# A change to a kernel

A Trainium2 kernel in raw Bass. Each change is traced through the code before it is run; then its result is given, and at the end why.

## The inputs

From the reference program:

~~~python
kernel_name = 'mk_gnn_preln_d1_gnn_r8_2806d4'
_drawn_inputs = setup_inputs
def setup_inputs(seed: int=0):
    np.random.seed(seed)
    _w = jnp.asarray
    def _rec_inputs():
        import jax
        import jax.numpy as jnp
        _gk = jax.random.key(seed)
        x = -0.000202 + 1 * jax.random.normal(jax.random.fold_in(_gk, 1), (12500, 64), jnp.float32)
        src = jax.random.randint(jax.random.fold_in(_gk, 2), (400000,), 0, 12500, jnp.int32)
        dst = jax.random.randint(jax.random.fold_in(_gk, 3), (400000,), 0, 12500, jnp.int32)
        _o = jnp.argsort(dst, stable=True)
        src = src[_o]
        dst = dst[_o]
        return (x, src, dst)
    x, src, dst = _rec_inputs()
    def _L0_gnn_setup():
        import jax, jax.numpy as jnp
        import numpy as np
        N_NODES = 12500
        N_EDGES = 200000
        IN_CH = 64
        OUT_CH = 64
        key = jax.random.key(seed)
        k1, k2, k3, k4 = jax.random.split(key, 4)
        x = jax.random.normal(k1, (N_NODES, IN_CH), dtype=jnp.float32)
        edge_index = jax.random.randint(k2, (2, N_EDGES), 0, N_NODES, dtype=jnp.int64)
        W1 = jax.random.normal(k3, (2 * IN_CH, OUT_CH), dtype=jnp.float32) * (1.0 / np.sqrt(2 * IN_CH))
        b1 = jnp.zeros((OUT_CH,), dtype=jnp.float32)
        W2 = jax.random.normal(k4, (OUT_CH, OUT_CH), dtype=jnp.float32) * (1.0 / np.sqrt(OUT_CH))
        b2 = jnp.zeros((OUT_CH,), dtype=jnp.float32)
        return {'x': x, 'edge_index': edge_index, 'W1': W1, 'b1': b1, 'W2': W2, 'b2': b2}
    _L0_gnn_all = _L0_gnn_setup()
    _L0_gnn_in = {k: v for k, v in _L0_gnn_all.items() if k in ('W1', 'b1', 'W2', 'b2')}
    del _L0_gnn_all
    return {'x': x, 'src': src, 'dst': dst, 'L0_gnn_W1': _L0_gnn_in['W1'], 'L0_gnn_b1': _L0_gnn_in['b1'], 'L0_gnn_W2': _L0_gnn_in['W2'], 'L0_gnn_b2': _L0_gnn_in['b2']}
def setup_inputs(seed=0):
    import zlib
    import numpy as np
    out = dict(_drawn_inputs(seed))
    spreads = {'L0_gnn_b1': (0.0, 0.1), 'L0_gnn_b2': (0.0, 0.1)}
    factors = {}
    for name, (base, spread) in spreads.items():
        noise = np.random.default_rng([zlib.crc32(name.encode()), seed]).standard_normal(out[name].shape)
        drawn = base * np.exp(spread * noise) if base else spread * noise
        out[name] = jnp.asarray(drawn.astype(out[name].dtype))
    for name, factor in factors.items():
        out[name] = (out[name] * factor).astype(out[name].dtype)
    return out
~~~

## The kernel

This version passes the check below. Parts that the changes do not touch are left out, as marked.

~~~python
from contextlib import ExitStack
import concourse.bass as bass
from concourse import mybir
F32 = mybir.dt.float32
BF16 = mybir.dt.bfloat16
FP16 = mybir.dt.float16
I32 = mybir.dt.int32
ALU = mybir.AluOpType
ACT = mybir.ActivationFunctionType
AX_X = mybir.AxisListType.X
FLT_MAX = 3.4028234663852886e38
EPS = 1e-5
P = 128
def edge_conv(nc, x, src, dst, W1, b1, W2, b2, out):
    N, C = x.shape
    E = src.shape[0]
    TILES = E // P
    CHUNK = 12
    RING = 18
    CHUNKS = TILES // CHUNK
    TAIL = TILES - CHUNKS * CHUNK
    assert E == P * TILES and 0 < TAIL <= 8 and TAIL % 2 == 1
    W = CHUNK * C
    GROUP = 8
    GROUPS = (CHUNK + GROUP - 1) // GROUP
    NP = 125
    NJ = N // NP
    SPARE = 96
    SPRAY = 112
    assert NP * NJ == N
    PIECES, PJ = 5, NJ // 5
    BLOCK = 160
    SAMPLES = E // BLOCK
    SCOLS = SAMPLES // NP
    SHALF = SCOLS // 2
    TO_WHOLE = 1.5 * (1 << 23)
    assert SCOLS * NP == SAMPLES
    BLK_RING = 28
    BATCH = 10
    SEARCHES = NJ + 1
    AE_RING = 2
    ZW = 2500
    ZEROS = TILES * C // ZW
    assert ZEROS * ZW == TILES * C
    ZQ = 4
    assert ZEROS % ZQ == 0
    OUT_OF_RANGE = float(1 << 22)
    OCTET = 8
    PAGES = -(-N // (OCTET * P))
    PARTS = 3
    QUARTER = 32
    assert N - (PAGES - 1) * OCTET * P <= OCTET * QUARTER and PARTS * QUARTER <= P
    KEYS_AHEAD, MATCH_AHEAD, PICK_AHEAD, CHOOSE_AHEAD = 5, 4, 3, 2
    FREE = 2
    PRESET_AT = 5
    PREFIX = 14
    FIRST_PICK = PICK_AHEAD
    def picks_in(c):
        return FIRST_PICK <= c < CHUNKS
    def pick_number(c):
        return c - FIRST_PICK
    def picks_below(c):
        return max(0, min(c, CHUNKS) - FIRST_PICK)
    def gathered_tiles(c):
        return (CHUNK - 1 if picks_in(c) else CHUNK) if c < CHUNKS else TAIL
    def gathered_count(c):
        return 16 * sum(gathered_tiles(d) for d in range(c % RING, c + 1, RING))
    BATCHED = 13
    BATCHES = -(-(CHUNKS + 1) // BATCHED)
    SRC_RING = 3
    SPLIT_AHEAD, FLAGS_AHEAD = KEYS_AHEAD + 2, 4
    MARKS = 2 * BATCHED
    assert CHUNKS % BATCHED == 0
    PAGES_FIRST = PAGES // 2 + 1
    with ExitStack() as ctx:
        def sb(name, shape, dt=F32):
            return ctx.enter_context(nc.sbuf_tensor(name, shape, dt))
        def psum(name, shape, dt=F32):
            return ctx.enter_context(nc.psum_tensor(name, shape, dt))
        def sem(name):
            return ctx.enter_context(nc.semaphore(name))
        a_table = nc.dram_tensor("a_table", [N, C], F32).ap()
        b_table = nc.dram_tensor("b_table", [N, C], F32).ap()
        a_edges = nc.dram_tensor("a_edges", [E, C], F32).ap()
        states = nc.dram_tensor("states", [E, C], F32).ap()
        rows = sb("rows", [P, RING, W])
        a_fill = sb("a_fill", [P, AE_RING, W])
        state = sb("state", [P, 2, W])
        zt = sb("zt", [P, GROUPS, 512])
        src_idx = sb("src_idx", [P, SRC_RING, BATCHED, CHUNK], I32)
        same = sb("same", [P, TILES])
        keep = sb("keep", [P, 2, 2, BATCHED * CHUNK])
        dst_all = sb("dst_all", [P, TILES + 1], I32)
        shared = sb("shared", [P, PAGES * PARTS * OCTET * C // 2])
# ... lines 95 to 99 left out
        a_rows = sb("a_rows", [P, NJ, C])
# ... lines 101 to 110 left out
        b2_rows = sb("b2_rows", [P, C])
        dst_rows = rows[:, 0:5, :].rearrange("p s w -> p (s w)").bitcast(I32)[:, 0:SCOLS * BLOCK]
        smp_i = dst_rows.rearrange("p (m k) -> p m k", k=BLOCK)[:, :, 0]
        smp = sb("smp", [P, 4, SCOLS])
# ... lines 115 to 120 left out
        column = marks[:, 2, :, 0:SEARCHES]
        ones_b = sb("ones_b", [P, SEARCHES], BF16)
        nid_i = sb("nid_i", [P, SEARCHES], I32)
        nid_half = sb("nid_half", [P, SEARCHES])
        blk = sb("blk", [P, SEARCHES])
        blk_idx = sb("blk_idx", [P, SEARCHES], I32)
        below = sb("below", [P, SEARCHES])
        first = sb("first", [P, SEARCHES])
        empty = sb("empty", [P, NJ])
        first_idx = sb("first_idx", [P, NJ], I32)
        last_idx = sb("last_idx", [P, NJ], I32)
        tmp_n = sb("tmp_n", [P, NJ])
        stat = sb("stat", [P, PIECES, 5, PJ])
        eps = sb("eps", [P, 1])
        lane = sb("lane", [P, 12])
        lane_i = sb("lane_i", [P, 2], I32)
        diag = sb("diag", [P, 2, P])
        caps = sb("caps", [C, 2, P])
        carry = sb("carry", [C, P])
        carry_cap = sb("carry_cap", [C, P])
        head = sb("head", [P, C])
        head_new = sb("head_new", [P, C])
        first_dst = sb("first_dst", [P, 1], I32)
        page_i = sb("page_i", [P, PAGES], I32)
# ... lines 145 to 158 left out
        ps_t = psum("ps_t", [P, GROUPS, 512])
        ps_m = psum("ps_m", [P, GROUPS, 512])
        ps_s = psum("ps_s", [P, 512])
        ps_g = psum("ps_g", [P, 2, 512])
        ps_x = psum("ps_x", [P, 512])
        ps_k = [ps_s[:, 0:P], ps_x[:, 0:P]]
        x_loaded = [sem(f"x_loaded{q}") for q in range(PIECES)]
        weights_loaded = sem("weights_loaded")
        w2_loaded = sem("w2_loaded")
        samples_loaded = sem("samples_loaded")
        dst_loaded = sem("dst_loaded")
        zero_row_set = sem("zero_row_set")
        zeros_stored = [sem(f"zeros_stored{s}") for s in range(ZQ)]
        w2_cleared = sem("w2_cleared")
        pool_const = sem("pool_const")
        pool_step = sem("pool_step")
        pool_ranks = sem("pool_ranks")
        dve_step = sem("dve_step")
        fill_step = sem("fill_step")
# ... lines 178 to 196 left out
        scatter_ready = sem("scatter_ready")
        a_scattered = sem("a_scattered")
# ... lines 199 to 212 left out
        relu_done = sem("relu_done")
        messages = sem("messages")
        state_stored = [sem(f"state_stored{s}") for s in range(2)]
        last_turned = sem("last_turned")
        carry_ready = sem("carry_ready")
        carry_turned = sem("carry_turned")
        head_loaded = sem("head_loaded")
        head_ready = sem("head_ready")
        head_stored = sem("head_stored")
        maxima_preset = sem("maxima_preset")
        maxima = [sem(f"maxima{g}") for g in range(NJ // BATCH)]
        x_again = sem("x_again")
        out_ready = sem("out_ready")
        out_stored = sem("out_stored")
        page_loaded = [sem(f"page_loaded{s}") for s in range(2)]
        page_part = sem("page_part")
        page_left = sem("page_left")
        table_ready = sem("table_ready")
        picks_set = sem("picks_set")
# ... lines 232 to 248 left out
        ROW_PARTS = ((0, SPRAY), (SPRAY, NP))
        def at(index, column):
            return bass.IndirectOffsetOnAxis(ap=index[:, column:column + 1], axis=0)
        def pairs(tiles):
            return [(k, min(2, tiles - k)) for k in range(0, tiles, 2)]
        def groups(tiles):
            return [(g, min(GROUP, tiles - g * GROUP)) for g in range((tiles + GROUP - 1) // GROUP)]
        block = ctx.enter_context(nc.Block())
        @block.sync
        def _(sp):
            for a, b in ROW_PARTS:
                sp.dma_start(dst_rows[a:b, :], dst.rearrange("(p k) -> p k", p=NP)[a:b, :]).then_inc(samples_loaded, 16)
            for q in range(PIECES):
                for a, b in ROW_PARTS:
                    sp.dma_start(xs[a:b, q * PJ:(q + 1) * PJ, :],
                                 x_nodes[a:b, q * PJ:(q + 1) * PJ, :]).then_inc(x_loaded[q], 16)
            def load_src(q):
                tiles = min(BATCHED * CHUNK, TILES - q * BATCHED * CHUNK)
                sp.dma_start(src_idx[:, q % SRC_RING, :, :].rearrange("p k t -> p (k t)")[:, 0:tiles],
                             src_lanes[:, q * BATCHED * CHUNK:q * BATCHED * CHUNK + tiles]
                             ).then_inc(src_loaded[q % SRC_RING], 16)
            for q in range(SRC_RING):
                load_src(q)
            sp.dma_start(dst_all[:, 1:], dst_lanes).then_inc(dst_loaded, 16)
            sp.wait_ge(zero_row_set, 1)
            for z in range(ZEROS):
                if z >= ZQ:
                    sp.wait_ge(zeros_stored[z % ZQ], 16 * (z // ZQ))
                sp.dma_start(a_lanes[:, z * ZW:(z + 1) * ZW], zero_rows).then_inc(zeros_stored[z % ZQ], 16)
            for s in range(ZQ):
                sp.wait_ge(zeros_stored[s], 16 * ZEROS // ZQ)
            sp.wait_ge(a_scattered, 16 * NJ)
            sp.wait_ge(page_part, PAGES * PARTS)
            for c in range(CHUNKS + 1):
                if c % BATCHED == 1 and SRC_RING <= c // BATCHED + 2 < BATCHES:
                    q = c // BATCHED + 2
                    over = (q - SRC_RING) * BATCHED + BATCHED - 1
                    sp.wait_ge(gathered[over % RING], gathered_count(over))
                    sp.wait_ge(keys_split, q - SRC_RING + 1)
                    load_src(q)
                tiles = CHUNK if c < CHUNKS else TAIL
                if c >= 1:
                    sp.wait_ge(fill_step, (c - 1) * CHUNK + 1)
                sp.dma_start(a_fill[:, c % AE_RING, 0:tiles * C],
                             a_lanes[:, c * W:c * W + tiles * C]).then_inc(a_loaded[c % AE_RING], 16)
            sp.wait_ge(picked, picks_below(CHUNKS) + FREE)
            sp.wait_ge(head_stored, 16)
            for a, b in ROW_PARTS:
                sp.dma_start(xs[a:b, :, :], x_nodes[a:b, :, :]).then_inc(x_again, 16)
            for g in range(NJ // BATCH):
                sp.wait_ge(out_ready, g + 1)
                for a, b in ROW_PARTS:
                    sp.dma_start(out_nodes[a:b, g * BATCH:(g + 1) * BATCH, :],
                                 a_rows[a:b, g * BATCH:(g + 1) * BATCH, :]).then_inc(out_stored, 16)
            sp.wait_ge(out_stored, 32 * (NJ // BATCH))
        @block.gpsimd
        def _(pool):
            nc.gpsimd.iota(rank_i[:, :], pattern=[[1, P + 1]], base=0, channel_multiplier=0).then_inc(pool_ranks, 1)
            nc.gpsimd.iota(page_i[:, :], pattern=[[P, PAGES]], base=0, channel_multiplier=1).then_inc(pool_ranks, 1)
            nc.gpsimd.iota(nid_i[0:NP, :], pattern=[[1, SEARCHES]], base=0, channel_multiplier=NJ).then_inc(pool_const, 1)
            nc.gpsimd.memset(ones[:, :], 1.0).then_inc(pool_step, 1)
            nc.gpsimd.memset(ident[:, :], 0.0).then_inc(pool_step, 1)
            nc.gpsimd.iota(lane_i[:, 0:1], pattern=[[0, 1]], base=-1, channel_multiplier=TILES).then_inc(pool_const, 1)
            pool.wait_ge(pool_step, 2)
            nc.gpsimd.affine_select(out=ident[:, :], in_=ident[:, :], compare_op=ALU.not_equal, fill=1.0, base=0,
                                    pattern=[[-1, P]], channel_multiplier=1).then_inc(pool_const, 1)
            for h in range(2):
                pool.dma_start(w1_raw[h * C:(h + 1) * C, :, :],
                               W1.rearrange("(h c) n -> c h n", h=2)).then_inc(weights_loaded, 16)
            pool.dma_start(b1_rows[0:NP, :], b1.rearrange("(o c) -> o c", o=1).to_broadcast((NP, C))
                           ).then_inc(weights_loaded, 16)
            pool.dma_start(b2_rows[0:NP, :], b2.rearrange("(o c) -> o c", o=1).to_broadcast((NP, C))
                           ).then_inc(weights_loaded, 16)
            pool.wait_ge(w2_cleared, 1)
            for h in range(2):
                pool.dma_start(w2_diag[h * C:(h + 1) * C, h, :], W2).then_inc(w2_loaded, 16)
            def gather_chunk(c, done=None):
                q, j = divmod(c, BATCHED)
                if j == 0:
                    pool.wait_ge(src_loaded[q % SRC_RING], (q // SRC_RING + 1) * 16)
                for t in range(gathered_tiles(c)):
                    nc.gpsimd.indirect_dma_start(
                        out=rows[:, c % RING, t * C:(t + 1) * C], out_offset=None,
                        in_=b_table, in_offset=at(src_idx[:, q % SRC_RING, j, :], t)).then_inc(done or gathered[c % RING], 16)
            def search(a, b):
                for j in range(a, min(b, SEARCHES)):
                    if j >= BLK_RING:
                        pool.wait_ge(blk_used, j - BLK_RING + 1)
                    nc.gpsimd.indirect_dma_start(
                        out=blocks[:, j % BLK_RING, :], out_offset=None,
                        in_=dst_blocks, in_offset=at(blk_idx, j)).then_inc(blk_loaded[j % BLK_RING], 16)
            pool.wait_ge(blk_ready, 1)
            search(0, SEARCHES)
            pool.wait_ge(b_stored, 32 * PIECES)
            for c in range(PREFIX):
                gather_chunk(c)
            pool.wait_ge(scatter_ready, 1)
            for s in range(ZQ):
                pool.wait_ge(zeros_stored[s], 16 * ZEROS // ZQ)
            last_edge = pool.to_reg(E - 1)
            def scatter_a(a, b):
                for j in range(a, b):
                    nc.gpsimd.indirect_dma_start(
                        out=a_edges, out_offset=at(first_idx, j), in_=a_rows[:, j, :], in_offset=None,
                        bounds_check=last_edge, oob_is_err=False).then_inc(a_scattered, 16)
            scatter_a(0, BATCH)
            pool.wait_ge(lane_idx_ready, 1)
            pool.wait_ge(a_stored, 32)
            nc.gpsimd.indirect_dma_start(
                out=a_fill[:, AE_RING - 1, W - C:W], out_offset=None,
                in_=a_table, in_offset=at(first_dst, 0)).then_inc(ends_gathered, 16)
            scatter_a(BATCH, NJ)
            for c in range(PREFIX, RING):
                gather_chunk(c)
            for c in range(RING, CHUNKS + 1):
                pool.wait_ge(z_turned, (c - RING + 1) * GROUPS)
                if c < CHUNKS:
                    gather_chunk(c)
                else:
                    gather_chunk(c, ends_gathered)
            pool.wait_ge(state_stored[0], 16 * (CHUNKS // 2 + 1))
            pool.wait_ge(state_stored[1], 16 * (CHUNKS // 2))
            nc.gpsimd.indirect_dma_start(
                out=head[:, :], out_offset=None, in_=states, in_offset=at(lane_i, 1)).then_inc(head_loaded, 16)
            pool.wait_ge(head_ready, 1)
            nc.gpsimd.indirect_dma_start(
                out=states, out_offset=at(lane_i, 1), in_=head_new[:, :], in_offset=None).then_inc(head_stored, 16)
            pool.wait_ge(head_stored, 16)
            pool.wait_ge(maxima_preset, 1)
            for j in range(NJ):
                nc.gpsimd.indirect_dma_start(
                    out=a_rows[:, j, :], out_offset=None, in_=states, in_offset=at(last_idx, j),
                    bounds_check=last_edge, oob_is_err=False).then_inc(maxima[j // BATCH], 16)
        @block.scalar
        def _(act):
            act.dma_start(dst_all[1:P, 0:1], dst_lanes[0:P - 1, TILES - 1:TILES],
                          allow_slow_non_contiguous=True).then_inc(dst_loaded, 16)
            counted = [0]
            def count_blocks(until):
                for j in range(counted[0], until):
                    act.wait_ge(blk_loaded[j % BLK_RING], 16 * (j // BLK_RING + 1))
                    if j >= 2:
                        act.wait_ge(blk_used, j - 1)
                    nc.scalar.activation(junk_act[0:NP, j % 2 * BLOCK:(j % 2 + 1) * BLOCK], blocks[0:NP, j % BLK_RING, :],
                                         ACT.Sign, scale=-1.0, bias=nid_half[0:NP, j:j + 1],
                                         accum_out=below[0:NP, j:j + 1]).then_inc(blk_used, 1)
                counted[0] = until
            def square(q):
                act.wait_ge(centred, q + 1)
                if q >= 1:
                    act.wait_ge(var_ready, q)
                nc.scalar.activation(squares[0:NP, :], xs[0:NP, q * PJ:(q + 1) * PJ, :].rearrange("p j c -> p (j c)"),
                                     ACT.Square).then_inc(squared, 1)
            def deviation(q):
                act.wait_ge(var_ready, q + 1)
                nc.scalar.activation(stat[0:NP, q, 3, :], stat[0:NP, q, 2, :], ACT.Sqrt, scale=1.0 / C,
                                     bias=eps[0:NP, :]).then_inc(sd_ready, 1)
# ... lines 406 to 429 left out
            def load_page(g):
                first_row = g * OCTET * P
                full = min(P, (N - first_row) // OCTET)
                part = b_table[first_row:first_row + full * OCTET, :].rearrange("(l e) c -> l (e c)", e=OCTET)
                rest = (N - first_row) % OCTET if full < P else 0
                for top in range(0, PARTS * QUARTER, QUARTER) if g == PAGES - 1 else (0,):
                    act.dma_start(page[top:top + full, g % 2, :], part).then_inc(page_loaded[g % 2], 16)
                    if rest:
                        act.dma_start(page[top + full:top + full + 1, g % 2, 0:rest * C],
                                      b_table[N - rest:N, :].rearrange("(o e) c -> o (e c)", o=1)
                                      ).then_inc(page_loaded[g % 2], 16)
# ... lines 441 to 444 left out
            for r, s in ROW_PARTS:
                act.dma_start(a_nodes[r:s, :, :], a_rows[r:s, :, :]).then_inc(a_stored, 16)
            act.wait_ge(b_stored, 32 * PIECES)
            act.wait_ge(page_left, 1)
# ... lines 449 to 455 left out
            def flags(q):
                tiles = min(BATCHED * CHUNK, TILES - q * BATCHED * CHUNK)
                now = same[:, q * BATCHED * CHUNK:q * BATCHED * CHUNK + tiles]
                nc.scalar.activation(keep[:, q % 2, 0, 0:tiles], now, ACT.Relu)
                nc.scalar.activation(keep[:, q % 2, 1, 0:tiles], now, ACT.Copy, scale=FLT_MAX).then_inc(keep_ready, 1)
            def spread_keys(c):
                n = pick_number(c)
                q, j = divmod(c, BATCHED)
                act.wait_ge(keys_split, q + 1)
                act.wait_ge(keys_turned, n - 1 + FREE)
                nc.scalar.activation(key_diag[:, n % 2, :], ident_h[:, :], ACT.Copy,
                                     scale=key_octet[:, q % 2, 0, j:j + 1]).then_inc(keys_spread, 1)
            def mask(c):
                n = pick_number(c)
                act.wait_ge(picked, n + 1 + FREE)
                act.wait_ge(octets_marked, c // BATCHED + 1)
                act.wait_ge(chosen, n + FREE)
                for o in range(OCTET):
                    last = nc.scalar.activation(masked[:, o, :], ps_g[:, n % 2, o * C:(o + 1) * C], ACT.Copy,
                                                scale=octet_is[:, c % MARKS, o:o + 1])
                last.then_inc(octet_masked, 1)
            def step(c, k, tiles=CHUNK):
                if (c + FLAGS_AHEAD) % BATCHED == 0 and c >= BATCHED - FLAGS_AHEAD:
                    flags((c + FLAGS_AHEAD) // BATCHED)
                if picks_in(c + KEYS_AHEAD):
                    spread_keys(c + KEYS_AHEAD)
                for g, n in groups(tiles):
                    act.wait_ge(z_turned, c * GROUPS + g + 1)
                    full = n // 2 * P
                    last = nc.scalar.activation(zt[:, g, 0:full], ps_t[:, g, 0:full], ACT.Relu)
                    if n % 2:
                        last = nc.scalar.activation(zt[0:C, g, full:full + P], ps_t[0:C, g, full:full + P], ACT.Relu)
                    last.then_inc(relu_done, 1)
                if picks_in(c + CHOOSE_AHEAD):
                    mask(c + CHOOSE_AHEAD)
                act.wait_ge(max_step, c * CHUNK + tiles + 1)
                act.dma_start(state_lanes[:, c * W:c * W + tiles * C], state[:, k % 2, 0:tiles * C]
                              ).then_inc(state_stored[k % 2], 16)
            for g in range(PAGES):
# ... lines 495 to 498 left out
                for t in range(PARTS):
                    if t >= 1:
                        act.wait_ge(page_left, 1 + g * (PARTS - 1) + t)
                    nc.scalar.activation(table[:, g, t, :], page[:, g % 2, :], ACT.Copy).then_inc(page_part, 1)
                if g + 2 < PAGES:
                    act.wait_ge(page_part, (g + 1) * PARTS)
                    load_page(g + 2)
            act.wait_ge(page_part, PAGES * PARTS)
            for t in range(1, PARTS):
                quarter = slice(t * QUARTER, (t + 1) * QUARTER)
                nc.scalar.activation(table[quarter, PAGES - 1, 0, :], table[quarter, PAGES - 1, t, :],
                                     ACT.Copy).then_inc(table_ready, 1)
            act.wait_ge(same_ready, 1)
            flags(0)
            act.sem_inc(octet_masked, FREE)
            act.sem_inc(keys_spread, FREE)
            for c in range(-KEYS_AHEAD, 0):
                if picks_in(c + KEYS_AHEAD):
                    spread_keys(c + KEYS_AHEAD)
            for c in range(CHUNKS):
                step(c, c)
                if c == PRESET_AT:
                    act.wait_ge(a_scattered, 16 * NJ)
                    nc.scalar.activation(a_rows[0:NP, :, :], b2_rows[0:NP, :].rearrange("p (o c) -> p o c", o=1)
                                         .to_broadcast((NP, NJ, C)), ACT.Copy, scale=-1.0).then_inc(maxima_preset, 1)
            step(CHUNKS, CHUNKS, TAIL)
            act.wait_ge(state_stored[0], 16 * (CHUNKS // 2 + 1))
            act.wait_ge(state_stored[1], 16 * (CHUNKS // 2))
        @block.tensor
        def _(pe):
            for m in range(SCOLS):
                if m % SHALF == 0:
                    pe.wait_ge(samples_marked, m // SHALF + 1)
                nc.tensor.matmul(ps_s[0:NP, 0:SEARCHES], above[0:NP, m, 0:NP], ones_b[0:NP, :], start=m == 0, stop=False)
                last = nc.tensor.matmul(ps_s[0:NP, 0:SEARCHES], inside[0:NP, m, 0:NP], column[0:NP, m, :],
# ... lines 534 to 536 left out
            def turn_h(g):
                if 4 * g % PJ == 0:
                    pe.wait_ge(centred, 4 * g // PJ + 1)
                if g >= 2:
                    pe.wait_ge(ht_ready, g - 1)
                for a in range(2):
                    last = nc.tensor.transpose(ps_t[:, g % 2, a * NP:(a + 1) * NP],
                                               xs[0:NP, 4 * g + 2 * a:4 * g + 2 * a + 2, :].rearrange("p j c -> p (j c)"),
                                               ident[0:NP, 0:NP])
                last.then_inc(ht_ps, 1)
            def products(g):
                pe.wait_ge(ht_ready, g + 1)
                if g >= 2:
                    pe.wait_ge(a_ready, g - 1)
                    pe.wait_ge(b_ready, g - 1)
                for a in range(2):
                    last = nc.tensor.matmul(ps_m[0:NP, g % 2, a * 2 * P:(a + 1) * 2 * P], ht[:, g % 2, a * NP:(a + 1) * NP],
                                            w1_diag[:, :, :, :].rearrange("p h w n -> p (h w n)"), start=True, stop=True)
                last.then_inc(ab_ps, 1)
# ... lines 556 to 570 left out
            def turn_keys(c):
                n = pick_number(c)
                pe.wait_ge(keys_spread, n + 1 + FREE)
                pe.wait_ge(keys_matched, n - 1 + FREE)
                nc.tensor.matmul(ps_k[n % 2], ones_h[:, :], key_diag[:, n % 2, :], start=True, stop=True).then_inc(keys_turned, 1)
            def pick(c, pages):
                n = pick_number(c)
                half = n % 2
                if pages[0] == 0:
                    pe.wait_ge(keys_matched, n + 1 + FREE)
                    pe.wait_ge(octet_masked, n - 1 + FREE)
                for g in pages:
                    for t in range(PARTS if g < PAGES - 1 else 1):
                        last = nc.tensor.matmul(ps_g[:, half, :], key_is[:, half, g, :], table[:, g, t, :],
                                                start=(g, t) == (0, 0), stop=g == PAGES - 1)
                if pages[-1] == PAGES - 1:
                    last.then_inc(picked, 1)
            def step(c, k, tiles=CHUNK):
                for g, n in groups(tiles):
                    pe.wait_ge(z_ready, c * GROUPS + g + 1)
                    for a, m in pairs(n):
                        t = g * GROUP + a
                        last = nc.tensor.transpose(ps_t[0:m * C, g, a * C:a * C + P],
                                                   rows[:, k % RING, t * C:(t + m) * C], ident[:, :])
                    last.then_inc(z_turned, 1)
                if picks_in(c + PICK_AHEAD):
                    pick(c + PICK_AHEAD, range(PAGES_FIRST))
                for g, n in groups(tiles):
                    pe.wait_ge(relu_done, c * GROUPS + g + 1)
                    for a, m in pairs(n):
                        last = nc.tensor.matmul(ps_m[:, g, a * C:(a + m) * C], zt[0:m * C, g, a * C:a * C + P],
                                                w2_pair[0:m * C, 0:m * C], start=True, stop=True)
                    last.then_inc(messages, 1)
                if picks_in(c + KEYS_AHEAD):
                    turn_keys(c + KEYS_AHEAD)
                if picks_in(c + PICK_AHEAD):
                    pick(c + PICK_AHEAD, range(PAGES_FIRST, PAGES))
# ... lines 608 to 616 left out
            step(CHUNKS, CHUNKS, TAIL)
            pe.wait_ge(max_step, CHUNKS * CHUNK + TAIL + 1)
            nc.tensor.transpose(ps_s[0:C, P:2 * P], state[:, 0, (TAIL - 1) * C:TAIL * C], ident[:, :]).then_inc(last_turned, 1)
            pe.wait_ge(carry_ready, 1)
            nc.tensor.transpose(ps_s[:, 2 * P:2 * P + C], carry_cap[:, :], ident[0:C, 0:C]).then_inc(carry_turned, 1)
        @block.vector
        def _(dve):
            steps = [0]
            def link(instruction):
                steps[0] += 1
                instruction.then_inc(dve_step, 1)
                dve.wait_ge(dve_step, steps[0])
            nc.vector.memset(w2_diag[:, :, :], 0.0).then_inc(w2_cleared, 1)
            nc.vector.memset(zero_rows, 0.0).then_inc(zero_row_set, 1)
            nc.vector.memset(blk_idx[:, :], 0)
            nc.vector.memset(ones_b[:, :], 1.0)
            dve.wait_ge(pool_ranks, 2)
            link(nc.vector.tensor_copy(rank[:, :], rank_i[:, :]))
            dve.wait_ge(samples_loaded, 32)
            link(nc.vector.tensor_copy(smp[0:NP, 0, :], smp_i[0:NP, :]))
            link(nc.vector.tensor_scalar(smp[0:NP, 1, :], smp[0:NP, 0, :], 1.0 / NJ, 0.5 / NJ - 0.5, ALU.mult, ALU.add))
            link(nc.vector.tensor_scalar(smp[0:NP, 1, :], smp[0:NP, 1, :], TO_WHOLE, None, ALU.add))
            link(nc.vector.tensor_scalar(smp[0:NP, 2, :], smp[0:NP, 1, :], -TO_WHOLE, None, ALU.add))
            link(nc.vector.scalar_tensor_tensor(smp[0:NP, 3, :], smp[0:NP, 2, :], -float(NJ), smp[0:NP, 0, :],
                                                ALU.mult, ALU.add))
            def nodes(values, n):
                return values[0:NP, 0:n].rearrange("p (o n) -> p o n", o=1).to_broadcast((NP, SHALF, n))
            def samples(k, h, n):
                return smp[0:NP, k, h * SHALF:(h + 1) * SHALF].rearrange("p (m o) -> p m o", o=1).to_broadcast((NP, SHALF, n))
            for h in range(2):
                now = slice(h * SHALF, (h + 1) * SHALF)
                nc.vector.tensor_tensor(inside[0:NP, now, 0:NP], nodes(rank, NP), samples(2, h, NP), ALU.is_equal)
                nc.vector.tensor_tensor(above[0:NP, now, 0:NP], nodes(rank, NP), samples(2, h, NP), ALU.is_gt)
                nc.vector.tensor_tensor(column[0:NP, now, :], nodes(rank, SEARCHES), samples(3, h, SEARCHES),
                                        ALU.is_gt).then_inc(samples_marked, 1)
            nc.vector.memset(eps[:, :], EPS)
            nc.vector.memset(first_idx[:, :], int(OUT_OF_RANGE))
            nc.vector.memset(last_idx[:, :], int(OUT_OF_RANGE))
            nc.vector.memset(dst_all[0:1, 0:1], -1)
            nc.vector.memset(ones_h[:, :], 1.0)
            link(nc.vector.memset(w1_diag[:, :, :, :], 0.0))
            dve.wait_ge(pool_const, 3)
            nc.vector.tensor_scalar(nid_half[0:NP, :], nid_i[0:NP, :], -0.5, None, ALU.add).then_inc(consts_set, 1)
            dve.wait_ge(samples_counted, 1)
            link(nc.vector.tensor_scalar(blk[0:NP, :], ps_s[0:NP, 0:SEARCHES], -1.0, 0.0, ALU.add, ALU.max))
            nc.vector.tensor_copy(blk_idx[0:NP, :], blk[0:NP, :]).then_inc(blk_ready, 1)
            nc.vector.memset(page[:, :, :], 0.0).then_inc(page_left, 1)
            def piece(q):
                return xs[0:NP, q * PJ:(q + 1) * PJ, :]
            def spread(values):
                return values.rearrange("p (j o) -> p j o", o=1).to_broadcast((NP, PJ, C))
            def centre(q):
                dve.wait_ge(x_loaded[q], 32)
                s = stat[0:NP, q, :, :]
                link(nc.vector.tensor_reduce(s[:, 0, :], piece(q), AX_X, ALU.add))
                link(nc.vector.tensor_scalar(s[:, 1, :], s[:, 0, :], 1.0 / C, None, ALU.mult))
                nc.vector.tensor_tensor(piece(q), piece(q), spread(s[:, 1, :]), ALU.subtract).then_inc(centred, 1)
            def variance(q):
                dve.wait_ge(squared, q + 1)
                nc.vector.tensor_reduce(stat[0:NP, q, 2, :], squares[0:NP, :].rearrange("p (j c) -> p j c", c=C),
                                        AX_X, ALU.add).then_inc(var_ready, 1)
            for q in range(PIECES + 1):
                if q < PIECES:
                    centre(q)
                if q >= 1:
                    variance(q - 1)
            dve.wait_ge(weights_loaded, 64)
            for h in range(2):
                half = slice(h * C, (h + 1) * C)
                nc.vector.tensor_tensor(w1_diag[half, h, 0, :], w1_raw[half, 0, :], w1_raw[half, 1, :],
                                        ALU.subtract).then_inc(w1_ready, 1)
                nc.vector.tensor_copy(w1_diag[half, h, 1, :], w1_raw[half, 1, :]).then_inc(w1_ready, 1)
            nc.vector.memset(a_rows[SPARE:, :, :], 0.0)
            dve.wait_ge(sd_ready, PIECES)
            link(nc.vector.reciprocal(stat[0:NP, :, 4, :], stat[0:NP, :, 3, :]))
            def lanes():
                dve.wait_ge(dst_loaded, 32)
                nc.vector.tensor_copy(first_dst[:, :], dst_all[:, 1:2])
                nc.vector.tensor_scalar(lane[:, 0:1], dst_all[:, 1:2], 0.5, None, ALU.add).then_inc(lane_idx_ready, 1)
                link(nc.vector.tensor_tensor(same[:, 0:TILES], dst_all[:, 1:], dst_all[:, 0:TILES], ALU.is_equal))
                link(nc.vector.tensor_tensor(lane[:, 2:3], dst_all[:, 1:2], dst_all[:, TILES:TILES + 1], ALU.is_equal))
                link(nc.vector.tensor_tensor(lane[:, 3:4], lane[:, 2:3], same[:, 0:1], ALU.mult))
                dve.wait_ge(pool_const, 3)
                nc.vector.tensor_scalar(diag[:, 0, :], ident[:, :], same[:, 0:1], None, ALU.mult)
                nc.vector.tensor_scalar(diag[:, 1, :], ident[:, :], lane[:, 3:4], None, ALU.mult).then_inc(diag_ready, 1)
                dve.wait_ge(diag_ready, 1)
                nc.vector.tensor_scalar(same[:, 0:TILES], same[:, 0:TILES], 2.0, -1.0, ALU.mult, ALU.add).then_inc(same_ready, 1)
                dve.wait_ge(caps_ps, 1)
                link(nc.vector.tensor_scalar(caps[:, :, :].rearrange("p f q -> p (f q)"), ps_s[0:C, 0:2 * P],
# ... lines 706 to 710 left out
                    last = nc.vector.scalar_tensor_tensor(a_rows[0:NP, j, :], ps_m[0:NP, g % 2, j % 4 * 2 * C:(j % 4 * 2 + 1) * C],
                                                          stat[0:NP, j // PJ, 4, j % PJ:j % PJ + 1], b1_rows[0:NP, :],
                                                          ALU.mult, ALU.add)
                last.then_inc(a_ready, 1)
            lanes()
            dve.wait_ge(blk_used, SEARCHES)
            link(nc.vector.tensor_scalar(below[0:NP, :], below[0:NP, :], 0.5, BLOCK / 2.0, ALU.mult, ALU.add))
            link(nc.vector.scalar_tensor_tensor(first[0:NP, :], blk[0:NP, :], float(BLOCK), below[0:NP, :], ALU.mult, ALU.add))
            link(nc.vector.tensor_tensor(empty[0:NP, :], first[0:NP, 0:NJ], first[0:NP, 1:SEARCHES], ALU.is_equal))
            nc.vector.scalar_tensor_tensor(first_idx[0:NP, :], empty[0:NP, :], OUT_OF_RANGE, first[0:NP, 0:NJ],
                                           ALU.mult, ALU.add).then_inc(scatter_ready, 1)
            link(nc.vector.tensor_scalar(tmp_n[0:NP, :], first[0:NP, 1:SEARCHES], -1.0, 0.0, ALU.add, ALU.max))
            nc.vector.scalar_tensor_tensor(last_idx[0:NP, :], empty[0:NP, :], OUT_OF_RANGE, tmp_n[0:NP, :],
                                           ALU.mult, ALU.add)
            dve.wait_ge(first_count, 1)
            link(nc.vector.tensor_scalar(lane[:, 4:5], lane[:, 1:2], float(TILES), 0.5, ALU.add, ALU.mult))
            link(nc.vector.tensor_copy(lane[:, 5:6], lane_i[:, 0:1]))
            nc.vector.tensor_tensor(lane_i[:, 1:2], lane[:, 4:5], lane[:, 5:6], ALU.add).then_inc(caps_ready, 1)
            nc.vector.tensor_copy(ident_h[:, :], ident[:, :])
            link(nc.vector.tensor_copy(page_keys[:, :], page_i[:, :]))
            for t in range(1, PARTS):
                quarter = page_keys[t * QUARTER:(t + 1) * QUARTER, PAGES - 1:PAGES]
                nc.vector.tensor_scalar(quarter, quarter, -float(t * QUARTER), None, ALU.add)
            nc.vector.tensor_copy(octets[:, :], rank[:, 0:OCTET]).then_inc(picks_set, 1)
            for g in range(PAGES):
                for t in range(PARTS - 1):
                    dve.wait_ge(page_part, g * PARTS + t + 1)
                    nc.vector.tensor_tensor(page[:, g % 2, :], page[:, g % 2, :], table[:, g, t, :],
                                            ALU.subtract).then_inc(page_left, 1)
            dve.wait_ge(picks_set, 1)
            dve.sem_inc(max_step, 1)
            dve.sem_inc(keys_matched, FREE)
            dve.sem_inc(chosen, FREE)
            def tiles_of(c):
                return CHUNK if c < CHUNKS else TAIL
            def flag(c, kind, t):
                q, j = divmod(c, BATCHED)
                return keep[:, q % 2, kind, j * CHUNK + t:j * CHUNK + t + 1]
            def fill_ready(c):
                dve.wait_ge(a_loaded[c % AE_RING], (c // AE_RING + 1) * 16)
                dve.wait_ge(keep_ready, c // BATCHED + 1)
            def fill(c, t):
                slot = c % AE_RING
                if t == 0:
                    before = a_fill[:, 1 - slot, W - C:W]
                else:
                    before = a_fill[:, slot, (t - 1) * C:t * C]
                if c * CHUNK + t > 0:
                    dve.wait_ge(fill_step, c * CHUNK + t)
                here = a_fill[:, slot, t * C:(t + 1) * C]
                nc.vector.scalar_tensor_tensor(here, before, flag(c, 0, t), here,
                                               ALU.mult, ALU.add).then_inc(fill_step, 1)
            def add(c):
                dve.wait_ge(fill_step, c * CHUNK + tiles_of(c))
                if c < CHUNKS:
                    dve.wait_ge(gathered[c % RING], gathered_count(c))
                    if picks_in(c):
                        dve.wait_ge(chosen, pick_number(c) + 1 + FREE)
                else:
                    dve.wait_ge(ends_gathered, 16 + 16 * TAIL)
                for g, n in groups(tiles_of(c)):
                    part = slice(g * GROUP * C, (g * GROUP + n) * C)
                    nc.vector.tensor_tensor(rows[:, c % RING, part], rows[:, c % RING, part],
                                            a_fill[:, c % AE_RING, part], ALU.add).then_inc(z_ready, 1)
            def maximum(c, t):
                half = c % 2
# ... lines 777 to 781 left out
                else:
                    before = state[:, half, (t - 1) * C:t * C]
                dve.wait_ge(max_step, c * CHUNK + t + 1)
                nc.vector.scalar_tensor_tensor(state[:, half, t * C:(t + 1) * C], before,
                                               flag(c, 1, t), ps_m[:, g, r * C:(r + 1) * C],
# ... lines 787 to 804 left out
            def match_keys(c):
                n = pick_number(c)
                half = n % 2
                dve.wait_ge(keys_turned, n + 1 + FREE)
                dve.wait_ge(picked, n - 1 + FREE)
                nc.vector.tensor_tensor(
                    key_is[:, half, :, :],
                    ps_k[half].rearrange("p (o e) -> p o e", o=1).to_broadcast((P, PAGES, P)),
                    page_keys[:, :].rearrange("p (g o) -> p g o", o=1).to_broadcast((P, PAGES, P)),
                    ALU.is_equal).then_inc(keys_matched, 1)
            def choose(c):
                dve.wait_ge(octet_masked, pick_number(c) + 1 + FREE)
                nc.vector.tensor_reduce(rows[:, c % RING, W - C:W], masked[:, :, :].rearrange("p o c -> p c o"),
                                        AX_X, ALU.add).then_inc(chosen, 1)
            split_keys(0)
            for c in range(MATCH_AHEAD):
                if picks_in(c):
                    match_keys(c)
            LEAD = 2
            def fill_all(c):
                fill_ready(c)
                for t in range(CHUNK):
                    fill(c, t)
# ... lines 828 to 861 left out
            dve.wait_ge(carry_turned, 1)
            dve.wait_ge(head_loaded, 16)
            nc.vector.tensor_tensor(head_new[:, :], head[:, :], ps_s[:, 2 * P:2 * P + C], ALU.max).then_inc(head_ready, 1)
            dve.wait_ge(x_again, 32)
# ... lines 866 to 871 left out
_INS = ["x", "src", "dst", "L0_gnn_W1", "L0_gnn_b1", "L0_gnn_W2", "L0_gnn_b2"]
def kernel(**inputs):
# ... lines 874 to 879 left out
    for name in _INS:
        a = _np.ascontiguousarray(inputs[name])
        arrays[f"in_{name}_dram"] = a
        args.append(nc.dram_tensor(f"in_{name}_dram", a.shape, _mybir.dt.from_np(a.dtype), kind="ExternalInput").ap())
    shape = arrays["in_x_dram"].shape
    args.append(nc.dram_tensor("out_dram", shape, _mybir.dt.float32, kind="ExternalOutput").ap())
# ... lines 886 to 889 left out
~~~

## The check

Each version is built for the chip and then run in the instruction-level simulator with its race detector on. The run must end, and the outputs must be finite and agree with the reference within bounds. A version can fail by a data race, a semaphore race, a deadlock, NaN or inf, wrong values, a read of memory that it has not written, or a refusal by the build. The simulator fills memory that was never written with NaN and refuses most reads of bytes that still belong to an earlier tile. The race detector takes semaphore waits and drains, with what follows from them, as order. Queue order serves between TensorE's matmuls and transposes, except in the row-tile case below; on another engine it does not order a compute instruction's write after an earlier compute instruction's read, whatever the distance. It also counts as data races, when nothing orders them, two engines on one PSUM bank and 32-partition quadrant, reads included; two matmuls from different row tiles of one tiling mode into one bank and quadrant; and two Pool instructions in which different Q7 cores both read or both write the same 16 partitions, the cores being counted from each operand's start partition. A wait on an engine's compute instruction covers its earlier compute instructions. Most reads of SBUF or PSUM bytes last written under another tensor's name are refused, padding included.

## Change 1, to the kernel above

~~~diff
--- before.py
+++ after.py
@@ -15,8 +15,8 @@
     N, C = x.shape
     E = src.shape[0]
     TILES = E // P
-    CHUNK = 12
-    RING = 18
+    CHUNK = 10
+    RING = 21
     CHUNKS = TILES // CHUNK
     TAIL = TILES - CHUNKS * CHUNK
     assert E == P * TILES and 0 < TAIL <= 8 and TAIL % 2 == 1
@@ -44,7 +44,7 @@
     assert ZEROS * ZW == TILES * C
     ZQ = 4
     assert ZEROS % ZQ == 0
-    OUT_OF_RANGE = float(1 << 22)
+    assert E + P < 1 << 24
     OCTET = 8
     PAGES = -(-N // (OCTET * P))
     PARTS = 3
@@ -53,7 +53,7 @@
     KEYS_AHEAD, MATCH_AHEAD, PICK_AHEAD, CHOOSE_AHEAD = 5, 4, 3, 2
     FREE = 2
     PRESET_AT = 5
-    PREFIX = 14
+    PREFIX = 17
     FIRST_PICK = PICK_AHEAD
     def picks_in(c):
         return FIRST_PICK <= c < CHUNKS
@@ -81,8 +81,9 @@
             return ctx.enter_context(nc.semaphore(name))
         a_table = nc.dram_tensor("a_table", [N, C], F32).ap()
         b_table = nc.dram_tensor("b_table", [N, C], F32).ap()
-        a_edges = nc.dram_tensor("a_edges", [E, C], F32).ap()
-        states = nc.dram_tensor("states", [E, C], F32).ap()
+        edge_rows = nc.dram_tensor("a_edges", [E + P, C], F32).ap()
+        state_rows = nc.dram_tensor("states", [E + 1, C], F32).ap()
+        a_edges, states = edge_rows[0:E, :], state_rows[0:E, :]
         rows = sb("rows", [P, RING, W])
         a_fill = sb("a_fill", [P, AE_RING, W])
         state = sb("state", [P, 2, W])
@@ -127,11 +128,15 @@
         below = sb("below", [P, SEARCHES])
         first = sb("first", [P, SEARCHES])
         empty = sb("empty", [P, NJ])
+        away = sb("away", [P, NJ])
         first_idx = sb("first_idx", [P, NJ], I32)
         last_idx = sb("last_idx", [P, NJ], I32)
         tmp_n = sb("tmp_n", [P, NJ])
         stat = sb("stat", [P, PIECES, 5, PJ])
         eps = sb("eps", [P, 1])
+        no_edge = sb("no_edge", [1, C])
+        spare_i = sb("spare_i", [P, 1], I32)
+        spare = sb("spare", [P, 1])
         lane = sb("lane", [P, 12])
         lane_i = sb("lane_i", [P, 2], I32)
         diag = sb("diag", [P, 2, P])
@@ -165,7 +170,7 @@
         x_loaded = [sem(f"x_loaded{q}") for q in range(PIECES)]
         weights_loaded = sem("weights_loaded")
         w2_loaded = sem("w2_loaded")
-        samples_loaded = sem("samples_loaded")
+        samples_loaded = [sem(f"samples_loaded{h}") for h in range(2)]
         dst_loaded = sem("dst_loaded")
         zero_row_set = sem("zero_row_set")
         zeros_stored = [sem(f"zeros_stored{s}") for s in range(ZQ)]
@@ -219,7 +224,9 @@
         head_loaded = sem("head_loaded")
         head_ready = sem("head_ready")
         head_stored = sem("head_stored")
-        maxima_preset = sem("maxima_preset")
+        no_edge_row = sem("no_edge_row")
+        no_edge_set = sem("no_edge_set")
+        spare_set = sem("spare_set")
         maxima = [sem(f"maxima{g}") for g in range(NJ // BATCH)]
         x_again = sem("x_again")
         out_ready = sem("out_ready")
@@ -256,8 +263,10 @@
         block = ctx.enter_context(nc.Block())
         @block.sync
         def _(sp):
-            for a, b in ROW_PARTS:
-                sp.dma_start(dst_rows[a:b, :], dst.rearrange("(p k) -> p k", p=NP)[a:b, :]).then_inc(samples_loaded, 16)
+            for h in range(2):
+                now = slice(h * SHALF * BLOCK, (h + 1) * SHALF * BLOCK)
+                for a, b in ROW_PARTS:
+                    sp.dma_start(dst_rows[a:b, now], dst.rearrange("(p k) -> p k", p=NP)[a:b, now]).then_inc(samples_loaded[h], 16)
             for q in range(PIECES):
                 for a, b in ROW_PARTS:
                     sp.dma_start(xs[a:b, q * PJ:(q + 1) * PJ, :],
@@ -309,6 +318,8 @@
             nc.gpsimd.memset(ones[:, :], 1.0).then_inc(pool_step, 1)
             nc.gpsimd.memset(ident[:, :], 0.0).then_inc(pool_step, 1)
             nc.gpsimd.iota(lane_i[:, 0:1], pattern=[[0, 1]], base=-1, channel_multiplier=TILES).then_inc(pool_const, 1)
+            nc.gpsimd.iota(first_idx[:, :], pattern=[[0, NJ]], base=E, channel_multiplier=1).then_inc(spare_set, 1)
+            nc.gpsimd.iota(spare_i[:, :], pattern=[[0, 1]], base=E, channel_multiplier=1).then_inc(spare_set, 1)
             pool.wait_ge(pool_step, 2)
             nc.gpsimd.affine_select(out=ident[:, :], in_=ident[:, :], compare_op=ALU.not_equal, fill=1.0, base=0,
                                     pattern=[[-1, P]], channel_multiplier=1).then_inc(pool_const, 1)
@@ -345,12 +356,10 @@
             pool.wait_ge(scatter_ready, 1)
             for s in range(ZQ):
                 pool.wait_ge(zeros_stored[s], 16 * ZEROS // ZQ)
-            last_edge = pool.to_reg(E - 1)
             def scatter_a(a, b):
                 for j in range(a, b):
                     nc.gpsimd.indirect_dma_start(
-                        out=a_edges, out_offset=at(first_idx, j), in_=a_rows[:, j, :], in_offset=None,
-                        bounds_check=last_edge, oob_is_err=False).then_inc(a_scattered, 16)
+                        out=edge_rows, out_offset=at(first_idx, j), in_=a_rows[:, j, :], in_offset=None).then_inc(a_scattered, 16)
             scatter_a(0, BATCH)
             pool.wait_ge(lane_idx_ready, 1)
             pool.wait_ge(a_stored, 32)
@@ -369,16 +378,16 @@
             pool.wait_ge(state_stored[0], 16 * (CHUNKS // 2 + 1))
             pool.wait_ge(state_stored[1], 16 * (CHUNKS // 2))
             nc.gpsimd.indirect_dma_start(
-                out=head[:, :], out_offset=None, in_=states, in_offset=at(lane_i, 1)).then_inc(head_loaded, 16)
+                out=head[:, :], out_offset=None, in_=state_rows, in_offset=at(lane_i, 1)).then_inc(head_loaded, 16)
             pool.wait_ge(head_ready, 1)
             nc.gpsimd.indirect_dma_start(
-                out=states, out_offset=at(lane_i, 1), in_=head_new[:, :], in_offset=None).then_inc(head_stored, 16)
+                out=state_rows, out_offset=at(lane_i, 1), in_=head_new[:, :], in_offset=None).then_inc(head_stored, 16)
             pool.wait_ge(head_stored, 16)
-            pool.wait_ge(maxima_preset, 1)
+            pool.wait_ge(a_scattered, 16 * NJ)
+            pool.wait_ge(no_edge_set, 16)
             for j in range(NJ):
                 nc.gpsimd.indirect_dma_start(
-                    out=a_rows[:, j, :], out_offset=None, in_=states, in_offset=at(last_idx, j),
-                    bounds_check=last_edge, oob_is_err=False).then_inc(maxima[j // BATCH], 16)
+                    out=a_rows[:, j, :], out_offset=None, in_=state_rows, in_offset=at(last_idx, j)).then_inc(maxima[j // BATCH], 16)
         @block.scalar
         def _(act):
             act.dma_start(dst_all[1:P, 0:1], dst_lanes[0:P - 1, TILES - 1:TILES],
@@ -518,9 +527,10 @@
             for c in range(CHUNKS):
                 step(c, c)
                 if c == PRESET_AT:
-                    act.wait_ge(a_scattered, 16 * NJ)
-                    nc.scalar.activation(a_rows[0:NP, :, :], b2_rows[0:NP, :].rearrange("p (o c) -> p o c", o=1)
-                                         .to_broadcast((NP, NJ, C)), ACT.Copy, scale=-1.0).then_inc(maxima_preset, 1)
+                    act.wait_ge(weights_loaded, 64)
+                    nc.scalar.activation(no_edge[:, :], b2_rows[0:1, :], ACT.Copy, scale=-1.0).then_inc(no_edge_row, 1)
+                    act.wait_ge(no_edge_row, 1)
+                    act.dma_start(state_rows[E:E + 1, :], no_edge[:, :]).then_inc(no_edge_set, 16)
             step(CHUNKS, CHUNKS, TAIL)
             act.wait_ge(state_stored[0], 16 * (CHUNKS // 2 + 1))
             act.wait_ge(state_stored[1], 16 * (CHUNKS // 2))
@@ -632,26 +642,27 @@
             nc.vector.memset(ones_b[:, :], 1.0)
             dve.wait_ge(pool_ranks, 2)
             link(nc.vector.tensor_copy(rank[:, :], rank_i[:, :]))
-            dve.wait_ge(samples_loaded, 32)
-            link(nc.vector.tensor_copy(smp[0:NP, 0, :], smp_i[0:NP, :]))
-            link(nc.vector.tensor_scalar(smp[0:NP, 1, :], smp[0:NP, 0, :], 1.0 / NJ, 0.5 / NJ - 0.5, ALU.mult, ALU.add))
-            link(nc.vector.tensor_scalar(smp[0:NP, 1, :], smp[0:NP, 1, :], TO_WHOLE, None, ALU.add))
-            link(nc.vector.tensor_scalar(smp[0:NP, 2, :], smp[0:NP, 1, :], -TO_WHOLE, None, ALU.add))
-            link(nc.vector.scalar_tensor_tensor(smp[0:NP, 3, :], smp[0:NP, 2, :], -float(NJ), smp[0:NP, 0, :],
-                                                ALU.mult, ALU.add))
             def nodes(values, n):
                 return values[0:NP, 0:n].rearrange("p (o n) -> p o n", o=1).to_broadcast((NP, SHALF, n))
             def samples(k, h, n):
                 return smp[0:NP, k, h * SHALF:(h + 1) * SHALF].rearrange("p (m o) -> p m o", o=1).to_broadcast((NP, SHALF, n))
             for h in range(2):
                 now = slice(h * SHALF, (h + 1) * SHALF)
+                dve.wait_ge(samples_loaded[h], 32)
+                link(nc.vector.tensor_copy(smp[0:NP, 0, now], smp_i[0:NP, now]))
+                link(nc.vector.tensor_scalar(smp[0:NP, 1, now], smp[0:NP, 0, now], 1.0 / NJ, 0.5 / NJ - 0.5, ALU.mult, ALU.add))
+                link(nc.vector.tensor_scalar(smp[0:NP, 1, now], smp[0:NP, 1, now], TO_WHOLE, None, ALU.add))
+                link(nc.vector.tensor_scalar(smp[0:NP, 2, now], smp[0:NP, 1, now], -TO_WHOLE, None, ALU.add))
+                link(nc.vector.scalar_tensor_tensor(smp[0:NP, 3, now], smp[0:NP, 2, now], -float(NJ), smp[0:NP, 0, now],
+                                                    ALU.mult, ALU.add))
                 nc.vector.tensor_tensor(inside[0:NP, now, 0:NP], nodes(rank, NP), samples(2, h, NP), ALU.is_equal)
                 nc.vector.tensor_tensor(above[0:NP, now, 0:NP], nodes(rank, NP), samples(2, h, NP), ALU.is_gt)
                 nc.vector.tensor_tensor(column[0:NP, now, :], nodes(rank, SEARCHES), samples(3, h, SEARCHES),
                                         ALU.is_gt).then_inc(samples_marked, 1)
             nc.vector.memset(eps[:, :], EPS)
-            nc.vector.memset(first_idx[:, :], int(OUT_OF_RANGE))
-            nc.vector.memset(last_idx[:, :], int(OUT_OF_RANGE))
+            nc.vector.memset(last_idx[:, :], E)
+            dve.wait_ge(spare_set, 2)
+            nc.vector.tensor_copy(spare[:, :], spare_i[:, :])
             nc.vector.memset(dst_all[0:1, 0:1], -1)
             nc.vector.memset(ones_h[:, :], 1.0)
             link(nc.vector.memset(w1_diag[:, :, :, :], 0.0))
@@ -717,11 +728,14 @@
             link(nc.vector.tensor_scalar(below[0:NP, :], below[0:NP, :], 0.5, BLOCK / 2.0, ALU.mult, ALU.add))
             link(nc.vector.scalar_tensor_tensor(first[0:NP, :], blk[0:NP, :], float(BLOCK), below[0:NP, :], ALU.mult, ALU.add))
             link(nc.vector.tensor_tensor(empty[0:NP, :], first[0:NP, 0:NJ], first[0:NP, 1:SEARCHES], ALU.is_equal))
-            nc.vector.scalar_tensor_tensor(first_idx[0:NP, :], empty[0:NP, :], OUT_OF_RANGE, first[0:NP, 0:NJ],
-                                           ALU.mult, ALU.add).then_inc(scatter_ready, 1)
+            link(nc.vector.tensor_scalar(away[0:NP, :], first[0:NP, 0:NJ], -1.0, spare[0:NP, :], ALU.mult, ALU.add))
+            link(nc.vector.tensor_tensor(away[0:NP, :], away[0:NP, :], empty[0:NP, :], ALU.mult))
+            nc.vector.tensor_tensor(first_idx[0:NP, :], away[0:NP, :], first[0:NP, 0:NJ], ALU.add).then_inc(scatter_ready, 1)
+            dve.wait_ge(scatter_ready, 1)
             link(nc.vector.tensor_scalar(tmp_n[0:NP, :], first[0:NP, 1:SEARCHES], -1.0, 0.0, ALU.add, ALU.max))
-            nc.vector.scalar_tensor_tensor(last_idx[0:NP, :], empty[0:NP, :], OUT_OF_RANGE, tmp_n[0:NP, :],
-                                           ALU.mult, ALU.add)
+            link(nc.vector.tensor_scalar(away[0:NP, :], tmp_n[0:NP, :], -1.0, float(E), ALU.mult, ALU.add))
+            link(nc.vector.tensor_tensor(away[0:NP, :], away[0:NP, :], empty[0:NP, :], ALU.mult))
+            nc.vector.tensor_tensor(last_idx[0:NP, :], away[0:NP, :], tmp_n[0:NP, :], ALU.add)
             dve.wait_ge(first_count, 1)
             link(nc.vector.tensor_scalar(lane[:, 4:5], lane[:, 1:2], float(TILES), 0.5, ALU.add, ALU.mult))
             link(nc.vector.tensor_copy(lane[:, 5:6], lane_i[:, 0:1]))
~~~

### Trace

1. Hunks in order.
- `CHUNK` 12→10, `RING` 18→21, `PREFIX` 14→17: rows, a_fill, state, src_idx, keep, `gathered`, loop counts.
- `OUT_OF_RANGE` goes; `a_edges` becomes `edge_rows` [E+128, C], `states` becomes `state_rows` [E+1, C].
- New SBUF: `away`, `no_edge`, `spare_i`, `spare`.
- Semaphores: `samples_loaded` becomes two; `maxima_preset` goes; `no_edge_row`, `no_edge_set`, `spare_set` arrive.
- The dst load and the smp chain are split into halves.
- Pool iotas fill `first_idx` and `spare_i`.
- Scatter, head and maxima DMAs use the larger tensors without a `bounds_check` argument.
- ACT's preset of `a_rows` becomes one DRAM row.
- DVE builds both indices through `away`.

2. Constants. E=400000 and TILES=3125, so CHUNKS=312 and TAIL=5, odd and at most 8. 312=24·13, so `CHUNKS % BATCHED == 0`; BATCHES=25. W=640 and GROUPS=2, with groups of 8 and 2 tiles. E+128 is below 2^24. Every printed assert holds.

3. Space. rows falls from 55296 to 53760 bytes per partition, and a_fill and state fall 1024 each. `away` adds 400, `no_edge` 256, the spares a few. The total shrinks. Semaphores grow by one for samples, three for RING and a net two for the rest.

4. Does `dst_rows` still fit in `rows[:, 0:5, :]`? It needs SCOLS·BLOCK = 20·160 = 3200 columns, and 5·640 = 3200 exactly. Slots 17..20 hold 2560 columns, where four slots held 3072; some aliases of other buffers are defined in lines left out and are not guessed at.

5. Samples. h=0 loads columns 0..1599, h=1 1600..3199, two DMAs each, so `dve.wait_ge(samples_loaded[h], 32)` means both landed. smp columns 0:10 then 10:20 are written through `link`, and the marks read only their own half. Gathers overwrite slots 0..4 only after `pool.wait_ge(blk_ready, 1)`, a later DVE instruction than every smp read.

6. Chunk pipeline by hand. c=0: fills raise fill_step to 10, and the load of chunk 1 needs 1, so the end row in `a_fill[:, 1, W - C:W]` has been read. Chunk 21 reuses slot 0 after z_turned 2. Batch 3 of src is loaded at c=14, after chunk 12's gathers and keys_split 1; chunk 39 first needs it. The last: chunk 312 is even, so 157 even and 156 odd stores match `CHUNKS // 2 + 1` and `CHUNKS // 2`, and the closing transpose reads `state[:, 0, ...]`.
ps_t and ps_m: PE reaches chunk c+1's transposes after waiting on both relu_done values of c. ACT's next relu follows max_step of all c's tiles, so ps_m is drained first. `maximum` is partly left out, as are DVE loop lines, and their inner waits cannot be checked.

7. keep: 130 columns per batch. flags(24) comes at c=308 with 5 tiles. The slot's earlier user, batch 22, ended at chunk 285, whose maxima ACT has already waited for. In order.

8. `first_idx`. Pool's iota writes E+p on all 128 partitions; DVE's `wait_ge(spare_set, 2)` precedes its write of rows 0:125. The scatter waits scatter_ready, which follows that wait, so partitions 125..127 are covered too. `spare` is copied as 400000+p, exact, and the following `link` on w1_diag covers its completion. An immediate with a pointer scalar is an ordinary fp32 pair of operands.
Values: an empty node gives (E+p−first)·1+first = E+p; others give first. The later overwrite of `away` follows `dve.wait_ge(scatter_ready, 1)`, so its reader has finished.

9. `last_idx`: an empty node gives E, pads are memset to E. The maxima gathers come after head_ready, a later DVE increment, so the index is complete. All indices lie within E+1 rows.

10. Row E of states. ACT waits weights_loaded 64, four DMAs of 16, then writes −b2 to `no_edge`, waits `no_edge_row`, stores. Pool waits `no_edge_set` 16 before reading. It is the value the removed preset supplied, so an empty node still cancels b2.

11. Waits removed with the preset: ACT's a_scattered and Pool's maxima_preset. Pool now has `wait_ge(a_scattered, 16 * NJ)`, and had a_stored 32 before, so the gathers' writes into a_rows follow every DMA read of it. The DVE writes precede scatter_ready.

12. Can scatters collide in the spare rows? Partitions 125..127 aim at rows E+125..E+127 in all 100 scatters, with no wait between them. Within one DMA the rows are distinct, which the Trainium skill asks for in an indirect scatter. Across DMAs the same rows are written, and the skill says that DMAs on a queue are not ordered, so on the machine these are unordered writes. The data is the same zeros from `memset(a_rows[SPARE:, :, :], 0.0)`, and nobody reads these rows: a_lanes loads cover edges only, by the printed uses. So no value is touched. Whether the detector objects depends on how it sees indirect targets. The earlier scatters already overlapped as whole-tensor writes without waits, so a detector judging by the declared extent cannot be flagging them; one judging by actual rows would newly flag rows E+125..E+127. The printed lines do not settle which, and this stays open.

13. Weighing. Values, counts, space and waits hold throughout. The riskiest new access is the repeated write of spare rows; its values are harmless, and the existing unwaited scatters suggest that such writes are tolerated. The forecast is a pass, with a data race in the spare rows as the main alternative.

Verdict before the run: it passes the check (chance of passing: 66 in 100).

### Result

The version failed with a data race.

~~~text
RaceCondition: Single-core race (core 0)
WRITE(a_edges) without proper synchronization with prior op WRITE(a_edges) that updates a_scattered to 16, but this WRITE only waited on a_scattered >= 0. Both are SDMA packets (numbered per (queue, engine) ring, over the whole run, in the order their producers registered them): prior is packet #263 on SWDGE queue 0 (qPoolDynamic) engine 15; current is packet #264 on SWDGE queue 0 (qPoolDynamic) engine 15: same ring (engine 15), but no packet from #263 up to (not including) #264 carries DMB or WB, and a bit on the later packet itself orders nothing before it. Remedy: DMB or WB on the earlier p [cut]
Prior Instruction I-1835 :  PL DMACopy out=[dt.float32@a_edges_set:[[64, 400128], [1, 64]]] in=[dt.float32@a_rows_set:[[6400, 128], [1, 64]], dt.int32@first_idx_set:[[100, 128], [1, 1]], R[Pool_last_index_1833]] queue=qPoolDynamic mode=Copy oob_is_err=True cce_op=AluOpType.bypass single_packet=False ant_dge_precooked=False  update:S[a_scattered]+=16
Current Instruction I-1838 :  PL DMACopy out=[dt.float32@a_edges_set:[[64, 400128], [1, 64]]] in=[dt.float32@a_rows_set+64:[[6400, 128], [1, 64]], dt.int32@first_idx_set+1:[[100, 128], [1, 1]], R[Pool_last_index_1836]] queue=qPoolDynamic mode=Copy oob_is_err=True cce_op=AluOpType.bypass single_packet=False ant_dge_precooked=False  update:S[a_scattered]+=16
~~~

## Trying a fix

Step 12 left this open: I-1835 and I-1838 are the scatters of columns 0 and 1, and packets #263 and #264 meet in `a_edges` spare rows. `E+p` ignores the column, so two empty nodes of one partition would collide too. Each partition and column needs its own row.

~~~diff
--- before.py
+++ after.py
@@ -45,5 +45,5 @@
     ZQ = 4
     assert ZEROS % ZQ == 0
-    assert E + P < 1 << 24
+    assert E + P * NJ < 1 << 24
     OCTET = 8
     PAGES = -(-N // (OCTET * P))
@@ -82,5 +82,5 @@
         a_table = nc.dram_tensor("a_table", [N, C], F32).ap()
         b_table = nc.dram_tensor("b_table", [N, C], F32).ap()
-        edge_rows = nc.dram_tensor("a_edges", [E + P, C], F32).ap()
+        edge_rows = nc.dram_tensor("a_edges", [E + P * NJ, C], F32).ap()
         state_rows = nc.dram_tensor("states", [E + 1, C], F32).ap()
         a_edges, states = edge_rows[0:E, :], state_rows[0:E, :]
@@ -136,6 +136,6 @@
         eps = sb("eps", [P, 1])
         no_edge = sb("no_edge", [1, C])
-        spare_i = sb("spare_i", [P, 1], I32)
-        spare = sb("spare", [P, 1])
+        spare_i = sb("spare_i", [P, NJ], I32)
+        spare = sb("spare", [P, NJ])
         lane = sb("lane", [P, 12])
         lane_i = sb("lane_i", [P, 2], I32)
@@ -319,6 +319,6 @@
             nc.gpsimd.memset(ident[:, :], 0.0).then_inc(pool_step, 1)
             nc.gpsimd.iota(lane_i[:, 0:1], pattern=[[0, 1]], base=-1, channel_multiplier=TILES).then_inc(pool_const, 1)
-            nc.gpsimd.iota(first_idx[:, :], pattern=[[0, NJ]], base=E, channel_multiplier=1).then_inc(spare_set, 1)
-            nc.gpsimd.iota(spare_i[:, :], pattern=[[0, 1]], base=E, channel_multiplier=1).then_inc(spare_set, 1)
+            nc.gpsimd.iota(first_idx[:, :], pattern=[[1, NJ]], base=E, channel_multiplier=NJ).then_inc(spare_set, 1)
+            nc.gpsimd.iota(spare_i[:, :], pattern=[[1, NJ]], base=E, channel_multiplier=NJ).then_inc(spare_set, 1)
             pool.wait_ge(pool_step, 2)
             nc.gpsimd.affine_select(out=ident[:, :], in_=ident[:, :], compare_op=ALU.not_equal, fill=1.0, base=0,
@@ -729,5 +729,5 @@
             link(nc.vector.scalar_tensor_tensor(first[0:NP, :], blk[0:NP, :], float(BLOCK), below[0:NP, :], ALU.mult, ALU.add))
             link(nc.vector.tensor_tensor(empty[0:NP, :], first[0:NP, 0:NJ], first[0:NP, 1:SEARCHES], ALU.is_equal))
-            link(nc.vector.tensor_scalar(away[0:NP, :], first[0:NP, 0:NJ], -1.0, spare[0:NP, :], ALU.mult, ALU.add))
+            link(nc.vector.tensor_tensor(away[0:NP, :], spare[0:NP, :], first[0:NP, 0:NJ], ALU.subtract))
             link(nc.vector.tensor_tensor(away[0:NP, :], away[0:NP, :], empty[0:NP, :], ALU.mult))
             nc.vector.tensor_tensor(first_idx[0:NP, :], away[0:NP, :], first[0:NP, 0:NJ], ALU.add).then_inc(scatter_ready, 1)
~~~

Spare targets become E+100p+j, from 400000 to 412799, inside the 412800 rows and exact in fp32, so no two scatters share a row. The two spare tensors grow by 792 bytes per partition in all, less than `rows` alone gave back. Semaphore counts stay. The remaining risk is a second fault in the chunk pipeline after the scatters, whose left-out lines this race may have hidden. A pass is likely. Chance of passing: 80 in 100.

The patched version passed the check.

The run confirms that the patched version passes; it was not run on a chip. It cures the fault: no two scatters share a spare row, and no wait is added. The scatters stay unwaited among themselves, and `edge_rows` grows by 12672 rows. That the two packets meet in spare rows is read from the code, since the message prints the tensor alone. The collision of empty nodes was not tested alone. No other printed place needs mending.

## Why change 1 failed

The deciding rule is in the message and the Trainium skill's DMA page: writes on one ring are not ordered by the ring; a completion wait orders them. Before the change, `bounds_check=last_edge` with `oob_is_err=False` dropped the idle partitions and empty nodes, and the remaining rows were distinct.

On a chip the writes are truly unordered, but the printed reads of `a_lanes` cover edges only, and partitions 125 to 127 carry zeros. No output depends on the winner, so only the checker objects (not run).

The trace in hindsight. Step 12 went wrong in its weighing. It found the collision, then said "The printed lines do not settle which, and this stays open", and step 13 took "the existing unwaited scatters" as a sign of tolerance. That reading needs the old scatters to overlap, which they did only as whole tensors. In the removed lines, `OUT_OF_RANGE` lay past `last_edge`, and non-empty nodes have distinct first edges, so by actual rows nothing met. The check counts two unordered writes to the same memory as a data race; harmless values give no exemption. So "Values, counts, space and waits hold throughout" in step 13 is false for the waits: nothing ordered the repeated writes of the spare rows.

The step also named only partitions 125 to 127. Step 8 computed E+p for an empty node without comparing columns, so it missed two empty nodes of one partition; the patched version's row E+100p+j separates both cases.

Step 7 misplaced batch 22: it covers chunks 286 to 298, and chunk 285 ends batch 21. At chunk 308 ACT has already waited for the maxima through chunk 307, so its conclusion holds.

To carry over. When out-of-bounds drops in unwaited indirect scatters are replaced by spare rows, list the row each partition takes in every DMA, idle partitions included: a row written by two DMAs that nothing orders is a race even if nothing reads it.
